# A change to a kernel

A Trainium2 kernel in Tile for eight cores. Each change is traced through the code before it is run; then its result is given, and at the end why.

## The inputs

From the reference program:

~~~python
kernel_name = 'mk_hybrid_d1_jaxref_r4_0f8b5d'
~~~

The reference program's inputs, by name, type and shape, before any split over the cores:

~~~text
L0_attn_a_x: bfloat16 [1, 2048, 512]
L0_attn_a_q_kernel: bfloat16 [512, 512]
L0_attn_a_k_kernel: bfloat16 [512, 128]
L0_attn_a_v_kernel: bfloat16 [512, 128]
L0_attn_a_out_kernel: bfloat16 [512, 512]
L0_attn_b_W_in: bfloat16 [512, 2096]
L0_attn_b_conv_w: bfloat16 [1056, 4]
L0_attn_b_conv_b: bfloat16 [1056]
L0_attn_b_A_log: bfloat16 [16]
L0_attn_b_D_skip: bfloat16 [16]
L0_attn_b_dt_bias: bfloat16 [16]
L0_attn_b_norm_w: bfloat16 [1024]
L0_attn_b_W_out: bfloat16 [1024, 512]
L0_ffn_gate_w: bfloat16 [1408, 512]
L0_ffn_up_w: bfloat16 [1408, 512]
L0_ffn_down_w: bfloat16 [512, 1408]
L0_ffn_gate_s: bfloat16 [1408]
L0_ffn_up_s: bfloat16 [1408]
L0_ffn_down_s: bfloat16 [512]
~~~

## The kernel

This version passes the check below. Parts that the changes do not touch are left out, as marked.

~~~python
import numpy as np
import concourse.bass as bass
from concourse import mybir
BF = mybir.dt.bfloat16
F32 = mybir.dt.float32
I32 = mybir.dt.int32
AF = mybir.ActivationFunctionType
ALU = mybir.AluOpType
AX = mybir.AxisListType
ALLCORES = ("core_a", "core_b", "hbm")
GRP = [list(range(8))]
NI = 11
def input_shard_spec():
    return {"L0_attn_a_x": (None, ALLCORES, None)}
def _tables():
    import ml_dtypes
    p = np.arange(128)
    ident = np.eye(128)
    t1 = (p[:, None] > p[None, :]).astype(np.float32)
    t2 = (p[:, None] <= p[None, :]).astype(np.float32)
    bd = ((p[:, None] // 16) == (np.arange(512)[None, :] // 64)).astype(np.float32)
    ones = np.ones((128, 128))
# ... lines 23 to 29 left out
    rope = np.concatenate([cos, sin], 1).astype(ml_dtypes.bfloat16)
# ... lines 31 to 38 left out
def kernel(tc, ins, outs):
    nc = tc.nc
    V, S, T, G = nc.vector, nc.scalar, nc.tensor, nc.gpsimd
# ... lines 42 to 49 left out
    with ExitStack() as es:
        P = es.enter_context(tc.sbuf_pool(name="pp", bufs=1))
        W = es.enter_context(tc.sbuf_pool(name="ww", bufs=2))
        def pt(shape, dt, name):
            return P.tile(shape, dt, name=name)
        def wt(shape, dt, name, bufs=None):
            return W.tile(shape, dt, name=name, tag=name, **({} if bufs is None else {"bufs": bufs}))
        P0P = tc.sbuf_pool(name="p0s", bufs=1)
        P0 = P0P.__enter__()
        def w0(shape, dt, name):
            return P0.tile(shape, dt, name=name, tag=name, bufs=2)
        def p0t(shape, dt, name):
            return P0.tile(shape, dt, name=name)
# ... lines 63 to 68 left out
        nc.scalar.dma_start(out=cst[:], in_=const_d[:, :])
        ident = cst[:, 0:128]
        T1 = cst[:, 128:256]
        T2 = cst[:, 256:384]
        ones = cst[:, 384:512]
        bdm = cst[:, 512:1024]
        wqkv = p0t([128, 4, 768], BF, "wqkv")
        nc.sync.dma_start(out=wqkv[:, :, 512:640], in_=ins["L0_attn_a_k_kernel"].rearrange("(k p) n -> p k n", p=128))
        nc.scalar.dma_start(out=wqkv[:, :, 640:768], in_=ins["L0_attn_a_v_kernel"].rearrange("(k p) n -> p k n", p=128))
        rope = pt([128, 2, 64], BF, "rope")
        nc.sync.dma_start(out=rope[:], in_=rope_d[bass.ds(pid * 256, 256), :].rearrange("(n p) c -> p n c", p=128))
        nc.sync.dma_start(out=wqkv[:, :, 0:512], in_=ins["L0_attn_a_q_kernel"].rearrange("(k p) n -> p k n", p=128))
        gw = p0t([128, 2, 512], BF, "gw")
        uw = p0t([128, 2, 512], BF, "uw")
        dw = p0t([128, 2, 4, 128], BF, "dw")
        gs = pt([128, 2], BF, "gs")
        us = pt([128, 2], BF, "us")
        dsc = pt([128, 4], BF, "dsc")
        wo = pt([128, 4, 512], BF, "wo")
        win = pt([128, 4, 2096], BF, "win")
        wout = pt([128, 8, 512], BF, "wout")
        tab = pt([128, 72], F32, "tab")
        cw = pt([128, 8, 4], BF, "cw")
        cwB = pt([128, 4], BF, "cwB")
        cwC = pt([128, 4], BF, "cwC")
        cbr = pt([1, 1056], BF, "cbr")
        dtb = pt([1, 16], BF, "dtb")
        alog = pt([128, 16], BF, "alog")
        dsk = pt([128, 8], BF, "dsk")
        nw = pt([128, 8], BF, "nw")
        with nc.allow_non_contiguous_dma(reason="small parameter loads"):
            for a in range(2):
                o = pid * 128 + 384 * a
                nc.sync.dma_start(out=gw[:, a, :], in_=ins["L0_ffn_gate_w"][bass.ds(o, 128), :])
                nc.sync.dma_start(out=uw[:, a, :], in_=ins["L0_ffn_up_w"][bass.ds(o, 128), :])
                nc.sync.dma_start(out=dw[:, a], in_=ins["L0_ffn_down_w"].rearrange("(k p) i -> p k i", p=128)[:, :, bass.ds(o, 128)])
                nc.sync.dma_start(out=gs[:, a : a + 1], in_=ins["L0_ffn_gate_s"].rearrange("(p o) -> p o", o=1)[bass.ds(o, 128), :])
                nc.sync.dma_start(out=us[:, a : a + 1], in_=ins["L0_ffn_up_s"].rearrange("(p o) -> p o", o=1)[bass.ds(o, 128), :])
            nc.sync.dma_start(out=dsc[:], in_=ins["L0_ffn_down_s"].rearrange("(n p) -> p n", p=128))
            nc.sync.dma_start(out=tab[:], in_=tab_d[bass.ds(pid * 128, 128), :])
            nc.sync.dma_start(out=cw[:], in_=ins["L0_attn_b_conv_w"][0:1024, :].rearrange("(k p) w -> p k w", p=128))
            for h in range(8):
                nc.sync.dma_start(out=cwB[16 * h : 16 * h + 16, :], in_=ins["L0_attn_b_conv_w"][1024:1040, :])
                nc.sync.dma_start(out=cwC[16 * h : 16 * h + 16, :], in_=ins["L0_attn_b_conv_w"][1040:1056, :])
            nc.sync.dma_start(out=cbr[:], in_=ins["L0_attn_b_conv_b"].rearrange("(o c) -> o c", o=1))
            nc.sync.dma_start(out=dtb[:], in_=ins["L0_attn_b_dt_bias"].rearrange("(o c) -> o c", o=1))
            nc.sync.dma_start(
                out=alog[:], in_=ins["L0_attn_b_A_log"].rearrange("(o c) -> o c", o=1).to_broadcast([128, 16])
            )
            for e in range(2):
                nc.sync.dma_start(
                    out=dsk[64 * e : 64 * e + 64, :],
                    in_=ins["L0_attn_b_D_skip"].rearrange("(k e) -> e k", e=2)[e : e + 1, :].to_broadcast([64, 8]),
                )
            nc.sync.dma_start(out=nw[:], in_=ins["L0_attn_b_norm_w"].rearrange("(k p) -> p k", p=128))
        eps = pt([128, 2], F32, "eps")
        V.memset(eps[:, 0:1], 1e-5)
        V.memset(eps[:, 1:2], 1e-6)
        def rsq_act(var, n, scale, eps_col, name):
            l = wt([128, n], F32, name + "_l")
            S.activation(l[:], var, AF.Ln, bias=eps[:, eps_col : eps_col + 1], scale=scale)
            r = wt([128, n], F32, name + "_r")
            S.activation(r[:], l[:], AF.Exp, scale=-0.5)
            return r
        def rsq_newton(var, eps_v, name):
            v = wt([128, 1], F32, name + "_v")
            V.tensor_scalar(v[:], var, eps_v, None, op0=ALU.add)
# ... lines 136 to 141 left out
            for it in range(3):
# ... lines 143 to 146 left out
                y = y2
            return y
        def layernorm_T(src, dst, bank, fast=False):
            st = wt([128, 6], F32, "bst")
            V.bn_stats(st[:], src)
            mv = wt([128, 2], F32, "bmv")
            V.bn_aggr(mv[:], st[:])
            if fast:
                r = rsq_act(mv[:, 1:2], 1, 1.0, 0, "lnr")
            else:
                r = rsq_newton(mv[:, 1:2], 1e-5, "lnn")
            xn = wt([128, 512], BF, "xn")
            V.tensor_scalar(xn[:], src, mv[:, 0:1], r[:], op0=ALU.subtract, op1=ALU.mult)
            tp = bank(BF)
            for k in range(4):
                T.transpose(tp[:, 128 * k : 128 * k + 128], xn[:, 128 * k : 128 * k + 128], ident)
            V.tensor_copy(dst, tp[:, 0:512].rearrange("p (k t) -> p k t", k=4))
        def rsq(var, scale, eps_col, name):
            return rsq_act(var, 1, scale, eps_col, name)
        KVW = 256 + 2 * 136
        send = p0t([128, KVW], BF, "send")
        vsend = send[:, 256:KVW].rearrange("p (c g d) -> p c g d", c=2, g=4)
        V.memset(send[:, 256:KVW], 1.0)
        kv = pt([128, 8, KVW], BF, "kv")
        qT = pt([128, 2, 2, 4, 128], BF, "qT")
        PS = tc.psum_pool(name="p0", bufs=1)
        ps0 = PS.__enter__()
        def p0bank(dt=F32):
            return ps0.tile([128, 512] if dt == F32 else [128, 1024], dt, name="b0" if dt == F32 else "b016", tag="b0", bufs=3)
        xnT1 = p0t([128, 2, 4, 128], BF, "xnT1")
        pk = ps0.tile([128, 2, 256], F32, name="pk")
        pq = [ps0.tile([128, 512], F32, name=f"pq{h}") for h in range(2)]
        for h in range(2):
            layernorm_T(xt[:, h, :], xnT1[:, h], p0bank, fast=True)
            for k in range(4):
                T.matmul(pk[:, h, :], lhsT=xnT1[:, h, k, :], rhs=wqkv[:, k, 512:768], start=(k == 0), stop=(k == 3))
        ssk = pt([128, 2], F32, "ssk")
        ssq = pt([128, 2], F32, "ssq")
        def rope_apply(src, r, h, nh, nm):
            b = w0([128, nh, 2, 16], BF, "b" + nm)
            V.tensor_copy(b[:].rearrange("p a b c -> p (a b c)"), src)
            rr = w0([128, 64], BF, "rr" + nm)
            V.tensor_scalar(rr[:], rope[:, h, :], r, None, op0=ALU.mult)
            a = w0([128, nh, 32], BF, "a" + nm)
            bb = w0([128, nh, 2, 16], BF, "bb" + nm)
            V.tensor_tensor(a[:], b[:].rearrange("p a b c -> p a (b c)"), rr[:, 0:32].unsqueeze(1).to_broadcast([128, nh, 32]), op=ALU.mult)
            for e in range(2):
                sb = rr[:, 32 + 16 * e : 48 + 16 * e].unsqueeze(1).to_broadcast([128, nh, 16])
                V.tensor_tensor(bb[:, :, e, :], b[:, :, 1 - e, :], sb, op=ALU.mult)
            return a, bb
        for h in range(2):
            sq = w0([128, 128], BF, "sqk")
            S.activation(sq[:], pk[:, h, 0:128], AF.Square, accum_out=ssk[:, h : h + 1])
        rk = rsq_act(ssk[:], 2, 1.0 / 128, 1, "rmsk")
        pkt = p0bank()
        for h in range(2):
            a, bb = rope_apply(pk[:, h, 0:128], rk[:, h : h + 1], h, 4, "k")
            f = w0([128, 128], BF, "fk")
            V.tensor_tensor(f[:], a[:].rearrange("p a b -> p (a b)"), bb[:].rearrange("p a b c -> p (a b c)"), op=ALU.add)
            S.activation(vsend[:, h, :, 0:32], pk[:, h, 128:256].rearrange("p (g d) -> p g d", g=4), AF.Copy)
            for u in range(2):
                T.matmul(
                    pkt[64 * h : 64 * h + 64, 128 * u : 128 * u + 128],
                    lhsT=f[:, 64 * u : 64 * u + 64],
                    rhs=ident,
                    start=True,
                    stop=True,
                    tile_position=(0, 64 * h),
                    skip_group_check=True,
                )
        V.tensor_copy(send[:, 0:256], pkt[:, 0:256])
        with tc.collective(replica_groups=GRP, shared_outs=[kv[:]], sems=1) as cc:
            (rs,) = cc.sems
            inc = cc.remote_dma_broadcast_einops(kv[:], send[:], remote_sem=rs, repeat="R p c -> S p R c")
            cc.wait_inc(rs, inc, acquire=[kv[:]])
        with nc.allow_non_contiguous_dma(reason="weight loads"):
            for w_, src in (
                (wo, ins["L0_attn_a_out_kernel"].rearrange("(k p) n -> p k n", p=128)),
                (win, ins["L0_attn_b_W_in"].rearrange("(k p) n -> p k n", p=128)),
                (wout, ins["L0_attn_b_W_out"].rearrange("(k p) n -> p k n", p=128)),
            ):
                G.tensor_copy(w_[0:1, 0, 0:1], kv[0:1, 0, 0:1])
                nc.sync.dma_start(out=w_[:], in_=src)
        for h in range(2):
            for k in range(4):
                T.matmul(pq[h][:], lhsT=xnT1[:, h, k, :], rhs=wqkv[:, k, 0:512], start=(k == 0), stop=(k == 3))
        for h in range(2):
            sq = w0([128, 512], BF, "sqq")
            S.activation(sq[:], pq[h][:], AF.Square, accum_out=ssq[:, h : h + 1])
        rq = rsq_act(ssq[:], 2, 1.0 / 512, 1, "rmsq")
        for h in range(2):
            a, bb = rope_apply(pq[h][:], rq[:, h : h + 1], h, 16, "q")
            f = w0([128, 2, 4, 2, 32], BF, "fq")
            for u in range(2):
                V.tensor_tensor(
                    f[:, u].rearrange("p j e d -> p e j d"),
                    a[:].rearrange("p (u e j) d -> p u e j d", u=2, e=2)[:, u],
                    bb[:].rearrange("p (u e j) b c -> p u e j (b c)", u=2, e=2)[:, u],
                    op=ALU.add,
                )
            for u in range(2):
                pt_ = p0bank()
                for j in range(4):
                    for c in range(2):
                        T.matmul(
                            pt_[64 * c : 64 * c + 64, 128 * j : 128 * j + 128],
                            lhsT=f[:, u, j].rearrange("p e d -> p (e d)"),
                            rhs=ident,
                            start=True,
                            stop=True,
                            tile_position=(0, 64 * c),
                            skip_group_check=True,
                        )
                V.tensor_copy(qT[:, h, u].rearrange("p j t -> p (j t)"), pt_[:])
        f32s = pt([128, 64], F32, "f32s")
        def f32copy(off, src, n):
            V.tensor_copy(f32s[:, off : off + n], src)
            return f32s[:, off : off + n]
        gsf = f32copy(0, gs[:], 2)
        usf = f32copy(2, us[:], 2)
        dsf = f32copy(4, dsc[:], 4)
        wsend = p0t([128, 2, 3, 512], BF, "wsend")
        WA = [pt([128, 8, 3, 512], BF, f"WA{a}") for a in range(2)]
        for a in range(2):
            V.tensor_scalar(gw[:, a, :], gw[:, a, :], gsf[:, a : a + 1], None, op0=ALU.mult)
            V.tensor_scalar(uw[:, a, :], uw[:, a, :], usf[:, a : a + 1], None, op0=ALU.mult)
            for k in range(4):
                V.tensor_scalar(dw[:, a, k, :], dw[:, a, k, :], dsf[:, k : k + 1], None, op0=ALU.mult)
            tp = p0bank(BF)
            for k in range(4):
                T.transpose(tp[:, 128 * k : 128 * k + 128], gw[:, a, 128 * k : 128 * k + 128], ident)
                T.transpose(tp[:, 512 + 128 * k : 640 + 128 * k], uw[:, a, 128 * k : 128 * k + 128], ident)
            V.tensor_copy(wsend[:, a, 0:2, :].rearrange("p n c -> p (n c)"), tp[:])
            tp = p0bank(BF)
            for k in range(4):
                T.transpose(tp[:, 128 * k : 128 * k + 128], dw[:, a, k, :], ident)
            V.tensor_copy(wsend[:, a, 2, :], tp[:, 0:512])
        for a in range(2):
            with tc.collective(replica_groups=GRP, shared_outs=[WA[a][:]], sems=1) as cc:
                (rs,) = cc.sems
                ov = WA[a][:].rearrange("p r n c -> p r (n c)")
                inc = cc.remote_dma_broadcast_einops(ov, wsend[:, a].rearrange("p n c -> p (n c)"), remote_sem=rs, repeat="R p c -> S p R c")
                cc.wait_inc(rs, inc, acquire=[WA[a][:]])
        PS.__exit__(None, None, None)
        P0P.__exit__(None, None, None)
        LATE = es.enter_context(tc.sbuf_pool(name="late", bufs=1, reuse_waits="tile"))
        def lt_(shape, dt, name):
            return LATE.tile(shape, dt, name=name)
        def unit(n):
            return (0, n) if n < 8 else (1, n - 3)
        def gT(k, n):
            a, r = unit(n)
            return WA[a][:, r, 0, 128 * k : 128 * k + 128]
        def uT(k, n):
            a, r = unit(n)
            return WA[a][:, r, 1, 128 * k : 128 * k + 128]
        def dT(n):
            a, r = unit(n)
            return WA[a][:, r, 2, :]
        PSA = tc.psum_pool(name="pa", bufs=1)
        pa = PSA.__enter__()
        def mbank(dt=F32):
            if dt == F32:
                return pa.tile([128, 512], F32, name="mb", tag="mb")
            return pa.tile([128, 1024], BF, name="mb16", tag="mb")
        encT = pt([128, 2, 4, 128], BF, "encT")
        SC = float(1.0 / np.sqrt(np.float32(32.0)))
        def attention(h):
            def scores(u, r):
                sp = [pa.tile([128, 2, 512], F32, name="sp", tag="sp", bufs=3) for _ in range(2)]
                for c in range(2):
                    for e in range(2):
                        o = 64 * c + 32 * e
                        T.matmul(
                            sp[c][:, e, :],
                            lhsT=kv[o : o + 32, r, 128 * u : 128 * u + 128],
                            rhs=qT[o : o + 32, h, u].rearrange("p j t -> p (j t)"),
                            start=True,
                            stop=True,
                            tile_position=(o, 0),
                        )
                return sp
            steps = [(u, r) for u in range(2) for r in range(8)]
            nxt = scores(*steps[0])
            for i, (u, r) in enumerate(steps):
                sp = nxt
                if r == 0:
                    acc = pa.tile([128, 8, 34], F32, name="acc", tag="acc")
                prs = []
                for c in range(2):
                    pr = wt([128, 2, 512], BF, "pr", bufs=4)
                    S.activation(pr[:], sp[c][:], AF.Exp, scale=SC)
                    prs.append(pr)
                if i + 1 < len(steps):
                    nxt = scores(*steps[i + 1])
                for c in range(2):
                    for e in range(2):
                        for j in range(4):
                            o = 256 + 136 * c + 34 * (2 * u + e)
                            T.matmul(
                                acc[:, 4 * e + j, 0:33],
                                lhsT=prs[c][:, e, 128 * j : 128 * j + 128],
                                rhs=kv[:, r, o : o + 33],
                                start=(r == 0 and c == 0 and e == 0 and j == 0),
                                stop=(r == 7 and c == 1 and e == 1 and j == 3),
                                skip_group_check=True,
                            )
                if r == 7:
                    rcp = wt([128, 8], F32, "rcp")
                    V.reciprocal(rcp[:], acc[:, :, 32])
                    enc = wt([128, 8, 32], BF, "enc")
                    V.tensor_tensor(enc[:], acc[:, :, 0:32], rcp[:].unsqueeze(2).to_broadcast([128, 8, 32]), op=ALU.mult)
                    tp = mbank(BF)
                    ev = enc[:].rearrange("p a b -> p (a b)")
                    for e in range(2):
                        T.transpose(tp[:, 128 * e : 128 * e + 128], ev[:, 128 * e : 128 * e + 128], ident)
                    V.tensor_copy(encT[:, h, 2 * u : 2 * u + 2, :], tp[:, 0:256].rearrange("p (e t) -> p e t", e=2))
                yield
        A = pt([128, 16], F32, "A")
        winBC = pt([128, 4, 2, 8, 16], BF, "winBC")
        cbBC = pt([1, 2, 8, 16], BF, "cbBC")
        one_r = pt([1, 256], BF, "one_r")
        diag = lt_([128, 8, 4, 128], BF, "diag")
        diagB = lt_([128, 4, 128], BF, "diagB")
        diagC = lt_([128, 4, 128], BF, "diagC")
        diagD = lt_([128, 8, 128], BF, "diagD")
        zs = lt_([128, 8, 256], BF, "zs")
        xpre = lt_([128, 10, 259], BF, "xpre")
        cwf = pt([128, 40], F32, "cwf")
        def weights_b():
            V.memset(one_r[:], 1.0)
            for m in range(2):
                o = 2048 + 16 * m
                V.tensor_copy(winBC[:, :, m], win[:, :, o : o + 16].unsqueeze(2).to_broadcast([128, 4, 8, 16]))
                o = 1024 + 16 * m
                V.tensor_copy(cbBC[:, m], cbr[:, o : o + 16].unsqueeze(1).to_broadcast([1, 8, 16]))
            yield
            V.tensor_copy(cwf[:, 0:32], cw[:].rearrange("p k w -> p (k w)"))
            V.tensor_copy(cwf[:, 32:36], cwB[:])
            V.tensor_copy(cwf[:, 36:40], cwC[:])
            for k in range(8):
                for w in range(4):
                    V.tensor_scalar(diag[:, k, w, :], ident, cwf[:, 4 * k + w : 4 * k + w + 1], None, op0=ALU.mult)
                yield
            for w in range(4):
                V.tensor_scalar(diagB[:, w, :], ident, cwf[:, 32 + w : 33 + w], None, op0=ALU.mult)
                V.tensor_scalar(diagC[:, w, :], ident, cwf[:, 36 + w : 37 + w], None, op0=ALU.mult)
            dskf = f32copy(26, dsk[:], 8)
            nwf = f32copy(34, nw[:], 8)
            yield
            for k in range(8):
                V.tensor_scalar(diagD[:, k, :], ident, dskf[:, k : k + 1], None, op0=ALU.mult)
                V.tensor_scalar(wout[:, k, :], wout[:, k, :], nwf[:, k : k + 1], None, op0=ALU.mult)
                yield
            al = wt([128, 16], F32, "al")
            V.tensor_scalar(al[:], alog[:], 87.0, None, op0=ALU.min)
            ae = wt([128, 16], F32, "ae")
            S.activation(ae[:], al[:], AF.Exp)
            V.tensor_scalar(A[:], ae[:], -1.0, None, op0=ALU.mult)
            yield
        x1 = pt([128, 2, 512], F32, "x1")
        x2 = pt([128, 2, 512], F32, "x2")
        x3 = x1
        xn3T = pt([128, 4, 259], BF, "xn3T")
        def ffn(xin, h, xout, bank, tanh=False, fast=False):
            xT = wt([128, 4, 128], BF, "fxT")
            layernorm_T(xin, xT[:], bank, fast=fast)
            yield
            hid = wt([128, NI, 128], BF, "hid")
            sg = wt([128, NI, 128], BF, "sg")
            for n0 in range(0, NI, 4):
                n1 = min(NI, n0 + 4)
                w = (n1 - n0) * 128
                pg = bank()
                for n in range(n0, n1):
                    o = 128 * (n - n0)
                    for k in range(4):
                        T.matmul(pg[:, o : o + 128], lhsT=gT(k, n), rhs=xT[:, k, :], start=(k == 0), stop=(k == 3))
                    if tanh:
                        yield
                sgv = sg[:, n0:n1, :].rearrange("p n t -> p (n t)")
                if tanh:
                    gb = wt([128, 512], BF, "gb", bufs=1)
                    V.tensor_copy(gb[:, 0:w], pg[:, 0:w])
                    th = wt([128, 512], BF, "th", bufs=1)
                    S.activation(th[:, 0:w], gb[:, 0:w], AF.Tanh, scale=0.5)
                    hg_ = wt([128, 512], BF, "hgt", bufs=1)
                    V.tensor_scalar(hg_[:, 0:w], th[:, 0:w], 0.5, 0.5, op0=ALU.mult, op1=ALU.add)
                    V.tensor_tensor(sgv, hg_[:, 0:w], gb[:, 0:w], op=ALU.mult)
                else:
                    S.activation(sgv, pg[:, 0:w], AF.Silu)
                pu = bank()
                for n in range(n0, n1):
                    o = 128 * (n - n0)
                    for k in range(4):
                        T.matmul(pu[:, o : o + 128], lhsT=uT(k, n), rhs=xT[:, k, :], start=(k == 0), stop=(k == 3))
                    if tanh:
                        yield
                V.tensor_tensor(hid[:, n0:n1, :].rearrange("p n t -> p (n t)"), sgv, pu[:, 0:w], op=ALU.mult)
                yield
            po = bank()
            for n in range(NI):
                T.matmul(po[:], lhsT=hid[:, n, :], rhs=dT(n), start=(n == 0), stop=(n == NI - 1))
                if tanh and n % 3 == 2:
                    yield
            V.tensor_tensor(xout, xin, po[:], op=ALU.add)
            yield
        def chain1(h, bank, tanh=False):
            po = bank()
            for j in range(4):
                T.matmul(po[:], lhsT=encT[:, h, j, :], rhs=wo[:, j, :], start=(j == 0), stop=(j == 3))
            V.tensor_tensor(x1[:, h, :], xt[:, h, :], po[:], op=ALU.add)
            yield
            yield from ffn(x1[:, h, :], h, x2[:, h, :], bank, tanh=tanh)
            layernorm_T(x2[:, h, :], xn3T[:, :, 3 + 128 * h : 131 + 128 * h], bank)
            yield
        def inproj(h, bank):
            c0 = 3 + 128 * h
            for q in range(2):
                pz = bank()
                for m in range(4):
                    n = 4 * q + m
                    for k in range(4):
                        T.matmul(pz[:, 128 * m : 128 * m + 128], lhsT=win[:, k, 128 * n : 128 * n + 128], rhs=xn3T[:, k, c0 : c0 + 128], start=(k == 0), stop=(k == 3))
                S.activation(zs[:, 4 * q : 4 * q + 4, 128 * h : 128 * h + 128], pz[:].rearrange("p (m t) -> p m t", m=4), AF.Silu)
                yield
            for q in range(3):
                px = bank()
                ms = range(4) if q < 2 else range(2)
                for m in ms:
                    for k in range(4):
                        if q < 2:
                            o = 1024 + 128 * (4 * q + m)
                            lt = win[:, k, o : o + 128]
                        else:
                            lt = winBC[:, k, m].rearrange("p a b -> p (a b)")
                        T.matmul(px[:, 128 * m : 128 * m + 128], lhsT=lt, rhs=xn3T[:, k, c0 : c0 + 128], start=(k == 0), stop=(k == 3))
                nm = len(ms)
                V.tensor_copy(xpre[:, 4 * q : 4 * q + nm, c0 : c0 + 128], px[:, 0 : 128 * nm].rearrange("p (m t) -> p m t", m=nm))
                yield
        def run(gen):
            for _ in gen:
                pass
        def interleave(main, side, ratio):
            acc = 0.0
            done = False
            for _ in main:
                acc += ratio
                while acc >= 1.0 and not done:
                    acc -= 1.0
                    try:
                        next(side)
                    except StopIteration:
                        done = True
            run(side)
        interleave(attention(0), weights_b(), 1.2)
        side = chain1(0, mbank, tanh=True)
        interleave(attention(1), side, 3.0)
        PSA.__exit__(None, None, None)
        PSB = tc.psum_pool(name="pb", bufs=8)
        pb = PSB.__enter__()
        def bank(dt=F32):
            if dt == F32:
                return pb.tile([128, 512], F32, name="xb", tag="xb")
            return pb.tile([128, 1024], BF, name="xb16", tag="xb")
        run(chain1(1, bank))
        run(inproj(0, bank))
        hs = pt([128, 4, 3], BF, "hs")
        V.tensor_copy(hs[:], xn3T[:, :, 256:259])
        hg = pt([128, 9, 12], BF, "hg")
        V.memset(hg[:, 0, :], 0.0)
        with tc.collective(replica_groups=GRP, shared_outs=[hg[:, 1:9, :]], sems=1) as cc:
            (rs,) = cc.sems
            inc = cc.remote_dma_broadcast_einops(hg[:, 1:9, :], hs[:].rearrange("p k t -> p (k t)"), remote_sem=rs, repeat="R p c -> S p R c")
            cc.wait_inc(rs, inc, acquire=[hg[:, 1:9, :]])
        run(inproj(1, bank))
        halo = pt([128, 12], BF, "halo")
        V.tensor_copy(halo[:], hg[:, bass.ds(pid, 1), :].rearrange("p a c -> p (a c)"))
        ph = bank()
        for m in range(10):
            for k in range(4):
                if m < 8:
                    o = 1024 + 128 * m
                    lt = win[:, k, o : o + 128]
                else:
                    lt = winBC[:, k, m - 8].rearrange("p a b -> p (a b)")
                T.matmul(ph[:, 4 * m : 4 * m + 3], lhsT=lt, rhs=halo[:, 3 * k : 3 * k + 3], start=(k == 0), stop=(k == 3))
        V.tensor_copy(xpre[:, :, 0:3], ph[:, 0:40].rearrange("p (m f) -> p m f", m=10)[:, :, 0:3])
        xs = lt_([128, 10, 256], BF, "xs")
        for m in range(10):
            if m % 2 == 0:
                pc = bank()
            o = 256 * (m % 2)
            for w in range(4):
                dg = diag[:, m, w, :] if m < 8 else (diagB if m == 8 else diagC)[:, w, :]
                T.matmul(pc[:, o : o + 256], lhsT=dg, rhs=xpre[:, m, w : w + 256], start=(w == 0), stop=False)
            if m < 8:
                cb = cbr[0:1, 128 * m : 128 * m + 128]
            else:
                cb = cbBC[:, m - 8].rearrange("p a b -> p (a b)")
# ... lines 547 to 561 left out
        for c in range(2):
# ... lines 563 to 612 left out
            for q in range(4):
# ... lines 614 to 618 left out
                L = wt([128, 4, 128], BF, "L")
# ... lines 620 to 627 left out
        with tc.collective(replica_groups=GRP, shared_outs=[sg_all[:]], sems=1) as cc:
            (rs,) = cc.sems
            inc = cc.remote_dma_broadcast_einops(sg_all[:], ssend[:], remote_sem=rs, repeat="R p c -> S p R c")
            cc.wait_inc(rs, inc, acquire=[sg_all[:]])
        tk = sg_all[:, :, 128:132].bitcast(F32)
        wj = pt([128, 2, 8], F32, "wj")
# ... lines 634 to 641 left out
        H = pt([128, 2, 2, 64], F32, "H")
# ... lines 643 to 689 left out
        for c in range(2):
            run(ffn(x3[:, c, :], c, osend[:, c, :], bank, fast=False))
            with tc.collective(replica_groups=GRP, shared_outs=[gath[:, :, c, :]], sems=1) as cc:
                (rs,) = cc.sems
                inc = cc.remote_dma_broadcast_einops(gath[:, :, c, :], osend[:, c, :], remote_sem=rs, repeat="R p c -> S p R c")
                cc.wait_inc(rs, inc, acquire=[gath[:, :, c, :]])
            for q in range(2):
                nc.sync.dma_start(
# ... lines 698 to 702 left out
~~~

## The check

Each version is built for the chip and then run in the instruction-level simulator with its race detector on. The run must end, and the outputs must be finite and agree with the reference within bounds. A version can fail by a data race, a semaphore race, a deadlock, NaN or inf, wrong values, a read of memory that it has not written, or a refusal by the build. The simulator fills memory that was never written with NaN and refuses most reads of bytes that still belong to an earlier tile. Tile gives a tile its slot at its first write; tiles of one tag take their slots in the order in which the code first writes them, while other ready work may be reordered; a deadlock over slots is found when the kernel is built. The race detector takes semaphore waits and drains, with what follows from them, as order. Queue order serves between TensorE's matmuls and transposes, except in the row-tile case below; on another engine it does not order a compute instruction's write after an earlier compute instruction's read, whatever the distance. It also counts as data races, when nothing orders them, two engines on one PSUM bank and 32-partition quadrant, reads included; two matmuls from different row tiles of one tiling mode into one bank and quadrant; and two Pool instructions in which different Q7 cores both read or both write the same 16 partitions, the cores being counted from each operand's start partition. A wait on an engine's compute instruction covers its earlier compute instructions. Most reads of SBUF or PSUM bytes last written under another tensor's name are refused, padding included.

## Change 1, to the kernel above

~~~diff
--- before.py
+++ after.py
@@ -78,9 +78,13 @@
         rope = pt([128, 2, 64], BF, "rope")
         nc.sync.dma_start(out=rope[:], in_=rope_d[bass.ds(pid * 256, 256), :].rearrange("(n p) c -> p n c", p=128))
         nc.sync.dma_start(out=wqkv[:, :, 0:512], in_=ins["L0_attn_a_q_kernel"].rearrange("(k p) n -> p k n", p=128))
-        gw = p0t([128, 2, 512], BF, "gw")
-        uw = p0t([128, 2, 512], BF, "uw")
-        dw = p0t([128, 2, 4, 128], BF, "dw")
+        x1 = pt([128, 2, 512], F32, "x1")
+        x2 = pt([128, 2, 512], F32, "x2")
+        x1b = x1[:].bitcast(BF)
+        x2b = x2[:].bitcast(BF)
+        gw = x1b[:, 0].rearrange("p (a c) -> p a c", a=2)
+        uw = x1b[:, 1].rearrange("p (a c) -> p a c", a=2)
+        dw = x2b[:, 0].rearrange("p (a k c) -> p a k c", a=2, k=4)
         gs = pt([128, 2], BF, "gs")
         us = pt([128, 2], BF, "us")
         dsc = pt([128, 4], BF, "dsc")
@@ -184,7 +188,7 @@
         ssq = pt([128, 2], F32, "ssq")
         def rope_apply(src, r, h, nh, nm):
             b = w0([128, nh, 2, 16], BF, "b" + nm)
-            V.tensor_copy(b[:].rearrange("p a b c -> p (a b c)"), src)
+            S.activation(b[:].rearrange("p a b c -> p (a b c)"), src, AF.Copy)
             rr = w0([128, 64], BF, "rr" + nm)
             V.tensor_scalar(rr[:], rope[:, h, :], r, None, op0=ALU.mult)
             a = w0([128, nh, 32], BF, "a" + nm)
@@ -199,15 +203,23 @@
             S.activation(sq[:], pk[:, h, 0:128], AF.Square, accum_out=ssk[:, h : h + 1])
         rk = rsq_act(ssk[:], 2, 1.0 / 128, 1, "rmsk")
         pkt = p0bank()
+        kb = P0.tile([128, 2, 4, 2, 16], BF, name="kb")
+        V.tensor_copy(kb[:].rearrange("p h g b c -> p h (g b c)"), pk[:, :, 0:128])
+        kr = P0.tile([128, 2, 64], BF, name="kr")
+        V.tensor_tensor(kr[:], rope[:], rk[:].unsqueeze(2).to_broadcast([128, 2, 64]), op=ALU.mult)
+        ka = P0.tile([128, 2, 4, 32], BF, name="ka")
+        kbb = P0.tile([128, 2, 4, 2, 16], BF, name="kbb")
+        V.tensor_tensor(ka[:], kb[:].rearrange("p h g b c -> p h g (b c)"), kr[:, :, 0:32].unsqueeze(2).to_broadcast([128, 2, 4, 32]), op=ALU.mult)
+        for e in range(2):
+            V.tensor_tensor(kbb[:, :, :, e, :], kb[:, :, :, 1 - e, :], kr[:, :, 32 + 16 * e : 48 + 16 * e].unsqueeze(2).to_broadcast([128, 2, 4, 16]), op=ALU.mult)
+        kf = P0.tile([128, 2, 128], BF, name="kf")
+        V.tensor_tensor(kf[:].rearrange("p h c -> p (h c)"), ka[:].rearrange("p h g d -> p (h g d)"), kbb[:].rearrange("p h g b c -> p (h g b c)"), op=ALU.add)
         for h in range(2):
-            a, bb = rope_apply(pk[:, h, 0:128], rk[:, h : h + 1], h, 4, "k")
-            f = w0([128, 128], BF, "fk")
-            V.tensor_tensor(f[:], a[:].rearrange("p a b -> p (a b)"), bb[:].rearrange("p a b c -> p (a b c)"), op=ALU.add)
             S.activation(vsend[:, h, :, 0:32], pk[:, h, 128:256].rearrange("p (g d) -> p g d", g=4), AF.Copy)
             for u in range(2):
                 T.matmul(
                     pkt[64 * h : 64 * h + 64, 128 * u : 128 * u + 128],
-                    lhsT=f[:, 64 * u : 64 * u + 64],
+                    lhsT=kf[:, h, 64 * u : 64 * u + 64],
                     rhs=ident,
                     start=True,
                     stop=True,
@@ -262,36 +274,40 @@
         def f32copy(off, src, n):
             V.tensor_copy(f32s[:, off : off + n], src)
             return f32s[:, off : off + n]
-        gsf = f32copy(0, gs[:], 2)
-        usf = f32copy(2, us[:], 2)
-        dsf = f32copy(4, dsc[:], 4)
-        wsend = p0t([128, 2, 3, 512], BF, "wsend")
-        WA = [pt([128, 8, 3, 512], BF, f"WA{a}") for a in range(2)]
-        for a in range(2):
-            V.tensor_scalar(gw[:, a, :], gw[:, a, :], gsf[:, a : a + 1], None, op0=ALU.mult)
-            V.tensor_scalar(uw[:, a, :], uw[:, a, :], usf[:, a : a + 1], None, op0=ALU.mult)
-            for k in range(4):
-                V.tensor_scalar(dw[:, a, k, :], dw[:, a, k, :], dsf[:, k : k + 1], None, op0=ALU.mult)
-            tp = p0bank(BF)
-            for k in range(4):
-                T.transpose(tp[:, 128 * k : 128 * k + 128], gw[:, a, 128 * k : 128 * k + 128], ident)
-                T.transpose(tp[:, 512 + 128 * k : 640 + 128 * k], uw[:, a, 128 * k : 128 * k + 128], ident)
-            V.tensor_copy(wsend[:, a, 0:2, :].rearrange("p n c -> p (n c)"), tp[:])
-            tp = p0bank(BF)
-            for k in range(4):
-                T.transpose(tp[:, 128 * k : 128 * k + 128], dw[:, a, k, :], ident)
-            V.tensor_copy(wsend[:, a, 2, :], tp[:, 0:512])
-        for a in range(2):
-            with tc.collective(replica_groups=GRP, shared_outs=[WA[a][:]], sems=1) as cc:
-                (rs,) = cc.sems
-                ov = WA[a][:].rearrange("p r n c -> p r (n c)")
-                inc = cc.remote_dma_broadcast_einops(ov, wsend[:, a].rearrange("p n c -> p (n c)"), remote_sem=rs, repeat="R p c -> S p R c")
-                cc.wait_inc(rs, inc, acquire=[WA[a][:]])
         PS.__exit__(None, None, None)
         P0P.__exit__(None, None, None)
         LATE = es.enter_context(tc.sbuf_pool(name="late", bufs=1, reuse_waits="tile"))
         def lt_(shape, dt, name):
             return LATE.tile(shape, dt, name=name)
+        diag = lt_([128, 8, 4, 128], BF, "diag")
+        wsend = diag[:].rearrange("p k w t -> p (k w t)")[:, 0:3072].rearrange("p (a n c) -> p a n c", a=2, n=3)
+        WA = [pt([128, 8, 3, 512], BF, f"WA{a}") for a in range(2)]
+        def weights():
+            gsf = f32copy(0, gs[:], 2)
+            usf = f32copy(2, us[:], 2)
+            dsf = f32copy(4, dsc[:], 4)
+            for a in range(2):
+                V.tensor_scalar(gw[:, a, :], gw[:, a, :], gsf[:, a : a + 1], None, op0=ALU.mult)
+                V.tensor_scalar(uw[:, a, :], uw[:, a, :], usf[:, a : a + 1], None, op0=ALU.mult)
+                for k in range(4):
+                    V.tensor_scalar(dw[:, a, k, :], dw[:, a, k, :], dsf[:, k : k + 1], None, op0=ALU.mult)
+                yield
+                tp = mbank(BF)
+                for k in range(4):
+                    T.transpose(tp[:, 128 * k : 128 * k + 128], gw[:, a, 128 * k : 128 * k + 128], ident)
+                    T.transpose(tp[:, 512 + 128 * k : 640 + 128 * k], uw[:, a, 128 * k : 128 * k + 128], ident)
+                V.tensor_copy(wsend[:, a, 0:2, :].rearrange("p n c -> p (n c)"), tp[:])
+                yield
+                tp = mbank(BF)
+                for k in range(4):
+                    T.transpose(tp[:, 128 * k : 128 * k + 128], dw[:, a, k, :], ident)
+                V.tensor_copy(wsend[:, a, 2, :], tp[:, 0:512])
+                yield
+                with tc.collective(replica_groups=GRP, shared_outs=[WA[a][:]], sems=1) as cc:
+                    (rs,) = cc.sems
+                    ov = WA[a][:].rearrange("p r n c -> p r (n c)")
+                    inc = cc.remote_dma_broadcast_einops(ov, wsend[:, a].rearrange("p n c -> p (n c)"), remote_sem=rs, repeat="R p c -> S p R c")
+                    cc.wait_inc(rs, inc, acquire=[WA[a][:]])
         def unit(n):
             return (0, n) if n < 8 else (1, n - 3)
         def gT(k, n):
@@ -366,7 +382,6 @@
         winBC = pt([128, 4, 2, 8, 16], BF, "winBC")
         cbBC = pt([1, 2, 8, 16], BF, "cbBC")
         one_r = pt([1, 256], BF, "one_r")
-        diag = lt_([128, 8, 4, 128], BF, "diag")
         diagB = lt_([128, 4, 128], BF, "diagB")
         diagC = lt_([128, 4, 128], BF, "diagC")
         diagD = lt_([128, 8, 128], BF, "diagD")
@@ -377,35 +392,34 @@
             V.memset(one_r[:], 1.0)
             for m in range(2):
                 o = 2048 + 16 * m
-                V.tensor_copy(winBC[:, :, m], win[:, :, o : o + 16].unsqueeze(2).to_broadcast([128, 4, 8, 16]))
+                G.tensor_copy(winBC[:, :, m], win[:, :, o : o + 16].unsqueeze(2).to_broadcast([128, 4, 8, 16]))
                 o = 1024 + 16 * m
-                V.tensor_copy(cbBC[:, m], cbr[:, o : o + 16].unsqueeze(1).to_broadcast([1, 8, 16]))
+                G.tensor_copy(cbBC[:, m], cbr[:, o : o + 16].unsqueeze(1).to_broadcast([1, 8, 16]))
             yield
-            V.tensor_copy(cwf[:, 0:32], cw[:].rearrange("p k w -> p (k w)"))
-            V.tensor_copy(cwf[:, 32:36], cwB[:])
-            V.tensor_copy(cwf[:, 36:40], cwC[:])
+            G.tensor_copy(cwf[:, 0:32], cw[:].rearrange("p k w -> p (k w)"))
+            G.tensor_copy(cwf[:, 32:36], cwB[:])
+            G.tensor_copy(cwf[:, 36:40], cwC[:])
             for k in range(8):
                 for w in range(4):
-                    V.tensor_scalar(diag[:, k, w, :], ident, cwf[:, 4 * k + w : 4 * k + w + 1], None, op0=ALU.mult)
+                    G.tensor_scalar(diag[:, k, w, :], ident, cwf[:, 4 * k + w : 4 * k + w + 1], None, op0=ALU.mult)
                 yield
             for w in range(4):
-                V.tensor_scalar(diagB[:, w, :], ident, cwf[:, 32 + w : 33 + w], None, op0=ALU.mult)
-                V.tensor_scalar(diagC[:, w, :], ident, cwf[:, 36 + w : 37 + w], None, op0=ALU.mult)
-            dskf = f32copy(26, dsk[:], 8)
-            nwf = f32copy(34, nw[:], 8)
+                G.tensor_scalar(diagB[:, w, :], ident, cwf[:, 32 + w : 33 + w], None, op0=ALU.mult)
+                G.tensor_scalar(diagC[:, w, :], ident, cwf[:, 36 + w : 37 + w], None, op0=ALU.mult)
+            G.tensor_copy(f32s[:, 26:34], dsk[:])
+            G.tensor_copy(f32s[:, 34:42], nw[:])
+            dskf, nwf = f32s[:, 26:34], f32s[:, 34:42]
             yield
             for k in range(8):
-                V.tensor_scalar(diagD[:, k, :], ident, dskf[:, k : k + 1], None, op0=ALU.mult)
-                V.tensor_scalar(wout[:, k, :], wout[:, k, :], nwf[:, k : k + 1], None, op0=ALU.mult)
+                G.tensor_scalar(diagD[:, k, :], ident, dskf[:, k : k + 1], None, op0=ALU.mult)
+                G.tensor_scalar(wout[:, k, :], wout[:, k, :], nwf[:, k : k + 1], None, op0=ALU.mult)
                 yield
             al = wt([128, 16], F32, "al")
-            V.tensor_scalar(al[:], alog[:], 87.0, None, op0=ALU.min)
+            G.tensor_scalar(al[:], alog[:], 87.0, None, op0=ALU.min)
             ae = wt([128, 16], F32, "ae")
             S.activation(ae[:], al[:], AF.Exp)
-            V.tensor_scalar(A[:], ae[:], -1.0, None, op0=ALU.mult)
+            G.tensor_scalar(A[:], ae[:], -1.0, None, op0=ALU.mult)
             yield
-        x1 = pt([128, 2, 512], F32, "x1")
-        x2 = pt([128, 2, 512], F32, "x2")
         x3 = x1
         xn3T = pt([128, 4, 259], BF, "xn3T")
         def ffn(xin, h, xout, bank, tanh=False, fast=False):
@@ -499,9 +513,10 @@
                     except StopIteration:
                         done = True
             run(side)
-        interleave(attention(0), weights_b(), 1.2)
-        side = chain1(0, mbank, tanh=True)
-        interleave(attention(1), side, 3.0)
+        with tc.manual_schedule(engines={mybir.EngineType.PE}):
+            interleave(attention(0), weights(), 1.0)
+            run(weights_b())
+            interleave(attention(1), chain1(0, mbank, tanh=True), 1.0)
         PSA.__exit__(None, None, None)
         PSB = tc.psum_pool(name="pb", bufs=8)
         pb = PSB.__enter__()
~~~

### Trace

1. The diff, hunk by hunk.
 - `x1`, `x2` move up in pool `pp`; `gw`, `uw`, `dw` become bf16 views of them and leave `p0s`.
 - `rope_apply`: the cast copy moves from VectorE to ScalarE.
 - The k rope is done for both h at once, in new tiles `kb`, `kr`, `ka`, `kbb`, `kf`; the `pkt` matmuls read `kf`.
 - The weight scaling, transposes and two collectives move from the p0 phase into generator `weights()`, with `mbank` for PSUM and `wsend` as a view of `diag`.
 - `diag` moves up; its old line goes.
 - `weights_b` moves from VectorE to GpSimd.
 - Driver: `with tc.manual_schedule(engines={mybir.EngineType.PE})`; `weights()` interleaves with `attention(0)` at 1.0, `weights_b` runs alone, and `chain1(0, ...)` interleaves with `attention(1)` at 1.0 instead of 3.0.

2. Views. `x1` is [128, 2, 512] F32, so its bitcast is [128, 2, 1024] BF. `x1b[:, 0]` is 1024 elements = 2·512 for `gw`; `x1b[:, 1]` serves `uw`; `x2b[:, 0]` is 2·4·128 = 1024 for `dw`. Do the loads and the reads share a tensor name? Yes, each DMA writes `x1` or `x2`, and `weights()` reads the same tensor. `x1[:, h, :]` is first written as fp32 in `chain1(0)`, after `interleave(attention(0), weights(), 1.0)` has ended with `run(side)`, so every reader of `gw` is traced earlier and the write gets a dependency on it. Closed.

3. k rope. `kb` takes `pk[:, :, 0:128]`, 2·128 elements, one PSUM input. `kr` is `rope` [128,2,64] times `rk` [128,2] broadcast on the last axis; both are written before. `ka` has [128,2,4,32] on all operands. `kbb` for e=0 reads half 1 times columns 32:48, for e=1 half 0 times 48:64, the same pairing as `rope_apply`. `kf[:, h, 64u:64u+64]` is 64 columns of h, matching the old `f`. Both halves of `kbb` are written before `kf` reads it. The values agree.

4. `b` by `S.activation(..., AF.Copy)`: ScalarE reads PSUM and writes bf16 SBUF, which is legal. The `pq` banks then have ScalarE readers only, behind TensorE with a tracked dependency. Closed.

5. `wsend` in `diag`. `diag` holds 8·4·128 = 4096 elements and the view uses 3072 = 2·3·512. The a=0 send reads [0:1536], the a=1 send [1536:3072], each written by two copies (1024 + 512) before its collective. `G.tensor_scalar(diag[:, k, w, :], ...)` comes after both in trace order and on the same tensor, so the overwrite waits for the sends. The removed block had its own tile. `WA` is first read in `chain1`, after `cc.wait_inc(... acquire=[WA[a][:]])`.

6. GpSimd work. Does any operand lie in PSUM? `win`, `cbr`, `cw`, `ident`, `f32s`, `wout`, `alog` are all SBUF. Every operand starts at partition 0, so core k serves the same 16 partitions in producer and consumer, and Tile adds waits for `cwf` to `diag`. `f32s` columns 26:42 are written before use. No fault here.

7. Space. `p0s` loses `gw`, `uw`, `dw`, `wsend` (2 KiB three times, and 6 KiB) and the old k tiles, and gains 512+256+512+512+512 = 2304 bytes. It shrinks. `pp` holds the same tiles and `late` too.

8. PSUM in `pa`, `bufs=1`: `sp` 3 slots of two banks = 6, `acc` 1, `mb` 1; 8 banks in all. Tag `mb` has one slot, shared by attention's `tp = mbank(BF)` and every bank of the side generator. Can a side tile be live across a yield when attention asks for `mb`?

9. First pairing, `attention(0)` with `weights()`. Each `tp` is written by transposes and emptied by a `V.tensor_copy` before the next `yield`. So no `mb` tile spans a yield. At attention step i=7 seven side calls are done (three yields per a, then the end); the slot frees by VectorE alone. The `sp` slots: scores(i+1) takes the third slot and one freed by `S.activation(pr[:], sp[c][:], ...)`, traced before it, so fixed order holds there. At i=8, `acc` waits for the VectorE reads of step 7. This pairing proceeds.

10. Second pairing, `attention(1)` with `chain1(0, mbank, tanh=True)`, one side call after each attention step. Calls:
 - after i=0, call 1: `po`, the `x1` add, `yield`;
 - after i=1, call 2: `layernorm_T`, `yield`;
 - after i=2, 3, 4, 5, calls 3 to 6: `pg` for n=0, 1, 2, 3, a `yield` after each because of `if tanh: yield`;
 - after i=6, call 7: the tanh chain empties `pg` through `gb`, then `pu = bank()`, matmuls for n=0 only, `yield`.
 Then i=7 runs with r == 7: scores(8), the acc matmuls, `rcp`, `enc`, `tp = mbank(BF)`, and `T.transpose(tp[...])`, all before its own yield.

11. State there. `pu` has the only `mb` slot, from its first write in call 7. Its last reader is `V.tensor_tensor(hid..., sgv, pu[:, 0:w], ...)`, which needs n=1, 2, 3, traced in calls 8 to 10 and after. The transposes into `tp` need the slot, so need that VectorE read, so need those TensorE matmuls. In the traced TensorE order the transposes come before those matmuls.

12. Could the scheduler hoist the `pu` matmuls over the blocked transposes? Without the new `with`, other ready work may be reordered, and the earlier version lived with `mb` tiles spanning yields in that way. `tc.manual_schedule(engines={mybir.EngineType.PE})` names TensorE; its body is not printed, but its name and argument say that TensorE keeps the written order. Then the transposes wait for `pu`'s release, `pu` waits for matmuls queued behind the transposes, and the cycle closes. The count does not depend on timing: ratio 1.0 is exact in the float accumulator.

13. Remaining: i=15 comes after 15 calls. After call 10 (`pu` n=3), call 11 is the `hid` multiply, calls 12 to 15 are `pg` for n=4 to 7, so `pg` is unread at i=15's `tp`; its reader, the `gb` copy, is on VectorE and all its matmuls come earlier. That place would go through; i=7 is the fault.

14. Weighing. Data moves, views and engines hold up. The fault met first is the slot cycle on `mb` at i=7 of `attention(1)`, certain once TensorE order is fixed, and expected to be found while the kernel is built. The doubt left is how strictly the manual schedule holds the order. A deadlock is the forecast.

Verdict before the run: it deadlocks (chance of passing: 9 in 100).

### Result

The version deadlocked.

~~~text
concourse.bass_interp.DeadlockException: Deadlock detected!
Tile mb16_1223 (needed by I-1224, InstMatmult from kernel.py::378) is waiting for a slot of tag 'mb' of pool 'pa' (bufs=1); all of that tag's slots are held by mb_1188.
If the tiles on a line above must be live at the same time, raise bufs= for their tag or give some of them another tag.
Core 0, ins I-1225, InstMatmult from kernel.py::378 deadlocked waiting for instruction I-1224, InstMatmult from kernel.py::378 to start in instruction I-1225
Core 0, ins I-1226, InstTensorCopy from kernel.py::379 deadlocked waiting for instruction I-1225, InstMatmult from kernel.py::378 to complete in instruction I-1226
Core 0, ins I-1226, InstTensorCopy from kernel.py::379 deadlocked waiting for instruction I-1224, InstMatmult from kernel.py::378 to complete in instruction I-1226
Core 0, ins I-1227, InstMatmult from kernel.py::456 deadlocked waiting for instruction I-1225, InstMatmult from kernel.py::378 to start in instruction I-1227
Core 0, ins I-1228, InstMatmult from kernel.py::456 deadlocked waiting for instruction I-1227, InstMatmult from kernel.py::456 to start in instruction I-1228
Core 0, ins I-1229, InstMatmult from kernel.py::456 deadlocked waiting for instruction I-1228, InstMatmult from kernel.py::456 to start in instruction I-1229
Core 0, ins I-1238, InstMatmult from kernel.py::336 deadlocked waiting for instruction I-1230, InstMatmult from kernel.py::456 to start in instruction I-1238
Core 0, ins I-1239, InstMatmult from kernel.py::336 deadlocked waiting for instruction I-1238, InstMatmult from kernel.py::336 to start in instruction I-1239
Core 0, ins I-1240, InstMatmult from kernel.py::336 deadlocked waiting for instruction I-1239, InstMatmult from /opt
~~~

## Trying a fix

Steps 10 to 12 found this. `mb16_1223` is attention's `tp`, first written by I-1224 at line 378; `mb_1188` is `pu`, whose remaining matmuls start at I-1227. I-1238, a scores matmul at line 336, confirms i=7. The repair gives `tp` a slot no suspended side tile holds.

~~~diff
--- before.py
+++ after.py
@@ -373,5 +373,5 @@
                     enc = wt([128, 8, 32], BF, "enc")
                     V.tensor_tensor(enc[:], acc[:, :, 0:32], rcp[:].unsqueeze(2).to_broadcast([128, 8, 32]), op=ALU.mult)
-                    tp = mbank(BF)
+                    tp = pa.tile([128, 1024], BF, name="acc16", tag="acc")
                     ev = enc[:].rearrange("p a b -> p (a b)")
                     for e in range(2):
~~~

`tp` takes the `acc` slot, whose last readers are `rcp` and `enc`; the transposes need `enc` anyway. The next `acc` waits only for the `encT` copy, which waits on nothing later in TensorE order. The tag stays one bank, so `pa` stays at eight. Tag `mb` then serves only the side generators, each tile emptied before the next. The risk left is a second fault in the moved collectives, the views or the Pool work, hidden until now. Chance of passing: 80 in 100.

The patched version passed the check.

The pass confirms that moving attention's `tp` to tag `acc` removes the build deadlock, with the whole of change 1 kept; no hidden fault showed. The patched version was not run on a chip, and no run tested a hunk alone. The patch cures the fault. It adds a dependency: the next `acc` now waits for the transposes and the `encT` copy, not just for `rcp` and `enc`. No other place needs mending.

## Why change 1 failed

A one-slot tag cannot pass to a new tile until the old tile's last reader has run, and that reader must not need work queued behind the new tile's first write. The fixed TensorE order comes, by name and argument, from `tc.manual_schedule(engines={mybir.EngineType.PE})`, whose body is not printed. The kernel before change 1 also yielded inside `pg` and `pu`, but had no such `with`, so later matmuls could go ahead.

On a chip. The build stops while the instructions are being ordered, so no program exists and nothing reaches a chip.

The trace in hindsight. The forecast was right, by the right cause. Steps 10 to 12 decided it and hold. Step 12 rested on a guess about how strictly `manual_schedule` holds TensorE; the line "waiting for instruction I-1225 ... to start" bears it out.

Step 13's claim that i=15 would go through was never run as it stood: the failing version stopped earlier, and in the patched version that `tp` no longer asks for `mb`.

To carry over. When a change pins one engine to trace order over interleaved generators, check at every yield each tag whose slots can all be held: if every tile that holds a slot has a last use that is, or needs, work on that engine placed after another generator's first write to a new tile of the tag on the same engine, the build deadlocks.
